# A change to a kernel

A Trainium2 kernel in Tile for eight cores. Each change is traced through the code before it is run; then its result is given, and at the end why.

## The inputs

From the reference program:

~~~python
kernel_name = 'mk_metaformer_d1_conv_nhwc384_1a5eb8'
_drawn_inputs = setup_float32
def setup_float32(seed: int = 0):
    np.random.seed(seed)
    _w = jnp.asarray
    def _rec_inputs():
        import jax
        import jax.numpy as jnp
        _gk = jax.random.key(0)
        x = -0.0005963 + 1.001 * jax.random.normal(jax.random.fold_in(_gk, 1), (8, 32, 32, 384), jnp.float32)
        return x
    x = _rec_inputs()
    def _L0_conv_setup():
        import jax, jax.numpy as jnp
        import numpy as np
        B, H, W, DIM = (8, 32, 32, 384)
        HEAD_DIM = 32
        NUM_HEADS = DIM // HEAD_DIM
        ATTN_DIM = NUM_HEADS * HEAD_DIM
        GP_NUM = 20
        key = jax.random.key(0)
        k1, k2, k3, k4 = jax.random.split(key, 4)
        x = jax.random.normal(k1, (B, H, W, DIM), dtype=jnp.float32)
        W_qkv = jax.random.normal(k2, (DIM, 3 * ATTN_DIM), dtype=jnp.float32) * DIM ** (-0.5)
        gp_w = jax.random.normal(k3, (GP_NUM, DIM), dtype=jnp.float32) * DIM ** (-0.5)
        t_param = jnp.ones((1,), dtype=jnp.float32)
        W_proj = jax.random.normal(k4, (ATTN_DIM, DIM), dtype=jnp.float32) * ATTN_DIM ** (-0.5)
        return {'x': x, 'W_qkv': W_qkv, 'gp_w': gp_w, 't_param': t_param, 'W_proj': W_proj}
    _L0_conv_all = _L0_conv_setup()
    _L0_conv_in = {k: v for k, v in _L0_conv_all.items() if k in ('W_qkv', 'gp_w', 't_param', 'W_proj', )}
    del _L0_conv_all
    def _L0_ffn_setup():
        import jax, jax.numpy as jnp
        import numpy as np
        D_MODEL = 384
        D_FF = 1536
        key = jax.random.key(0)
        k_x, k1, k2, k3, k4 = jax.random.split(key, 5)
        std = 0.02
        return {'x': jax.random.normal(k_x, (16, 2048, D_MODEL), dtype=jnp.float32), 'c_fc_1': std * jax.random.normal(k1, (1536, 32), dtype=jnp.float32), 'c_fc_2': std * jax.random.normal(k2, (1, 12), dtype=jnp.float32), 'c_proj_1': std * jax.random.normal(k3, (32, 1536), dtype=jnp.float32), 'c_proj_2': std * jax.random.normal(k4, (12, 1), dtype=jnp.float32)}
    _L0_ffn_all = _L0_ffn_setup()
    _L0_ffn_in = {k: v for k, v in _L0_ffn_all.items() if k in ('c_fc_1', 'c_fc_2', 'c_proj_1', 'c_proj_2', )}
    del _L0_ffn_all
    return {
        "x": x,
        "L0_conv_W_qkv": _L0_conv_in["W_qkv"],
        "L0_conv_gp_w": _L0_conv_in["gp_w"],
        "L0_conv_t_param": _L0_conv_in["t_param"],
        "L0_conv_W_proj": _L0_conv_in["W_proj"],
        "L0_ffn_c_fc_1": _L0_ffn_in["c_fc_1"],
        "L0_ffn_c_fc_2": _L0_ffn_in["c_fc_2"],
        "L0_ffn_c_proj_1": _L0_ffn_in["c_proj_1"],
        "L0_ffn_c_proj_2": _L0_ffn_in["c_proj_2"],
    }
def setup_float32(seed=0):
    import zlib
    import numpy as np
    out = dict(_drawn_inputs(seed))
    spreads = {}
    factors = {'L0_conv_gp_w': 8.0,
     'L0_ffn_c_fc_1': 8.0,
     'L0_ffn_c_fc_2': 8.0,
     'L0_ffn_c_proj_1': 8.0,
     'L0_ffn_c_proj_2': 8.0}
    for name, (base, spread) in spreads.items():
        noise = np.random.default_rng([zlib.crc32(name.encode()), seed]).standard_normal(out[name].shape)
        drawn = base * np.exp(spread * noise) if base else spread * noise
        out[name] = jnp.asarray(drawn.astype(out[name].dtype))
    for name, factor in factors.items():
        out[name] = (out[name] * factor).astype(out[name].dtype)
    return out
def setup_inputs():
    return {k: jnp.asarray(v).astype(jnp.bfloat16) for k, v in setup_float32(0).items()}
~~~

## The kernel

This version passes the check below. Lines that stand in the diff are not repeated here, as marked.

~~~python
from concourse import mybir
from concourse.masks import make_identity
from concourse.replica_groups import get_cc_xor_peer_info
BF = mybir.dt.bfloat16
F32 = mybir.dt.float32
AF = mybir.ActivationFunctionType
ALU = mybir.AluOpType
AX = mybir.AxisListType
NH = 12
# ... lines 10 to 72 stand in the diff
        nc.vector.reciprocal(rt[:], tf[:, 2:3])
        mv = sb.tile([128, NT, 2], F32, name="mv")
        rstd = sb.tile([128, NT], F32, name="rstd")
# ... lines 76 to 313 stand in the diff
                rank = arm.logical % 8
                if rank == 0:
# ... lines 316 to 329 stand in the diff
                    peer = get_cc_xor_peer_info(arm.logical, rank, node_id_4=arm.node_id_4)
                    for c in range(4):
                        ts = slice(2 * c, 2 * c + 2)
                        cc.remote_dma(outg[:, rank, ts, :], osb[:, ts, :], remote_sem=cc.sems[c], pid=peer.peer_pid,
                                      routing_id=peer.peer_routing_id, dma_engine_mask=peer.peer_dma_mask)
~~~

## The check

Each version is built for the chip and then run in the instruction-level simulator with its race detector on. The run must end, and the outputs must be finite and agree with the reference within bounds. A version can fail by a data race, a semaphore race, a deadlock, NaN or inf, wrong values, a read of memory that it has not written, or a refusal by the build. The simulator fills memory that was never written with NaN and refuses most reads of bytes that still belong to an earlier tile. Tile gives a tile its slot at its first write; tiles of one tag take their slots in the order in which the code first writes them, while other ready work may be reordered; a deadlock over slots is found when the kernel is built. The race detector takes semaphore waits and drains, with what follows from them, as order. Queue order serves between TensorE's matmuls and transposes, except in the row-tile case below; on another engine it does not order a compute instruction's write after an earlier compute instruction's read, whatever the distance. It also counts as data races, when nothing orders them, two engines on one PSUM bank and 32-partition quadrant, reads included; two matmuls from different row tiles of one tiling mode into one bank and quadrant; and two Pool instructions in which different Q7 cores both read or both write the same 16 partitions, the cores being counted from each operand's start partition. A wait on an engine's compute instruction covers its earlier compute instructions. Most reads of SBUF or PSUM bytes last written under another tensor's name are refused, padding included.

## Change 1, to the kernel above

~~~diff
--- before.py
+++ after.py
@@ -10,63 +10,62 @@
 NT = 8
 GP = 20
 SCALE = 32.0 ** -0.5
-LEAD = 4
+LEAD0 = 12
+LEAD = 14
+EARLY = 10
 def input_shard_spec():
     return {"x": (("core_a", "core_b", "hbm"), None, None, None)}
 def kernel(tc, ins, outs):
     nc = tc.nc
     x = ins["x"]
     out = outs[0]
-    sb = tc.sbuf_pool(name="sb", bufs=1)
-    ps = tc.psum_pool(name="ps", bufs=2)
-    with sb as sb, ps as ps, tc.sbuf_pool(name="wk", bufs=2) as wk:
-        def psm(dt=F32, name="m"):
-            return ps.tile([128, 512 if dt == F32 else 1024], dt, name=name, tag="m", bufs=2)
-        def pss(name="s"):
-            return ps.tile([128, 512], F32, name=name, tag="s", bufs=2)
-        def psg(dt=F32, name="g"):
-            return ps.tile([128, 1024 if dt == F32 else 2048], dt, name=name, tag="g", bufs=2)
-        xsb = sb.tile([128, NT, 384], BF, name="xsb")
+    with tc.sbuf_pool(name="sb", bufs=1) as sb, tc.psum_pool(name="ps", bufs=2) as ps, \
+            tc.sbuf_pool(name="wk", bufs=2) as wk:
+        def pst(tag, dt=F32):
+            n = 1024 if tag == "g" else 512
+            return ps.tile([128, n if dt == F32 else 2 * n], dt, name="ps_" + tag, tag=tag,
+                           bufs=2 if tag in "sg" else 1)
+        xsb = sb.tile([128, NT, 416], BF, name="xsb")
         xv = x[0].rearrange("h w c -> (h w) c").rearrange("(t p) c -> p t c", p=128)
+        tp = sb.tile([128, 1], BF, name="tp")
+        wx = sb.tile([128, 3, 1184], BF, name="wx")
+        gpin = sb.tile([GP, NH, 32], BF, name="gpin")
+        wpx = sb.tile([128, NH, 416], BF, name="wpx")
+        f1 = sb.tile([128, 12, 32], BF, name="f1")
+        p1 = sb.tile([32, 1536], BF, name="p1")
+        c2 = sb.tile([32, 12], BF, name="c2")
+        c2p = sb.tile([128, 12], BF, name="c2p")
         for t2 in range(4):
             eng = nc.sync if t2 % 2 == 0 else nc.scalar
-            eng.dma_start(out=xsb[:, 2 * t2:2 * t2 + 2, :], in_=xv[:, 2 * t2:2 * t2 + 2, :])
-        wx = sb.tile([128, 3, 1184], BF, name="wx")
+            eng.dma_start(out=xsb[:, 2 * t2:2 * t2 + 2, 0:384], in_=xv[:, 2 * t2:2 * t2 + 2, :])
+        nc.scalar.dma_start(out=tp[:], in_=ins["L0_conv_t_param"][:].unsqueeze(0).broadcast_to([128, 1]))
         nc.sync.dma_start(out=wx[:, :, 0:1152], in_=ins["L0_conv_W_qkv"].rearrange("(k p) c -> p k c", p=128))
-        gpin = sb.tile([GP, NH, 32], BF, name="gpin")
         nc.scalar.dma_start(out=gpin[:], in_=ins["L0_conv_gp_w"][:, :].flatten().rearrange("(h g d) -> g h d", h=NH, g=GP))
-        tp = sb.tile([128, 1], BF, name="tp")
-        nc.scalar.dma_start(out=tp[:], in_=ins["L0_conv_t_param"][:].unsqueeze(0).broadcast_to([128, 1]))
-        wpx = sb.tile([128, NH, 416], BF, name="wpx")
+        nc.sync.dma_start(out=c2[:], in_=ins["L0_ffn_c_fc_2"][:, :].broadcast_to([32, 12]))
+        nc.sync.dma_start(out=c2p[:], in_=ins["L0_ffn_c_proj_2"].rearrange("e o -> o e").broadcast_to([128, 12]))
         for q in range(4):
             nc.sync.dma_start(out=wpx[32 * q:32 * q + 32, :, 0:384],
                               in_=ins["L0_conv_W_proj"].rearrange("(h d) c -> d h c", d=32))
-        f1 = sb.tile([128, 12, 32], BF, name="f1")
         nc.sync.dma_start(out=f1[:], in_=ins["L0_ffn_c_fc_1"].rearrange("(i p) j -> p i j", p=128))
-        p1 = sb.tile([32, 1536], BF, name="p1")
         nc.sync.dma_start(out=p1[:], in_=ins["L0_ffn_c_proj_1"][:, :])
-        c2 = sb.tile([32, 12], BF, name="c2")
-        nc.sync.dma_start(out=c2[:], in_=ins["L0_ffn_c_fc_2"][:, :].broadcast_to([32, 12]))
-        c2p = sb.tile([32, 12], BF, name="c2p")
-        nc.sync.dma_start(out=c2p[:], in_=ins["L0_ffn_c_proj_2"].rearrange("e o -> o e").broadcast_to([32, 12]))
         ident = sb.tile([128, 128], BF, name="ident")
         make_identity(nc, ident[:])
+        mhalf = sb.tile([128, 4], F32, name="mhalf")
+        nc.gpsimd.memset(mhalf[:], -0.5)
         ones = sb.tile([128, 1], BF, name="ones")
-        nc.gpsimd.memset(ones[:], 1.0)
-        epst = sb.tile([128, 2], F32, name="epst")
-        nc.gpsimd.memset(epst[:, 0:1], 1e-6)
-        nc.gpsimd.memset(epst[:, 1:2], 1e-5)
+        nc.vector.memset(ones[:], 1.0)
         bd = sb.tile([128, 3, 4, GP], BF, name="bd")
-        nc.gpsimd.memset(bd[:], 0.0)
+        nc.vector.memset(bd[:], 0.0)
         gwt = sb.tile([128, NT, NH, 32], BF, name="gwt")
-        nc.gpsimd.memset(gwt[:], 0.0)
+        nc.gpsimd.memset(gwt[:, :, :, GP:32], 0.0)
         gwzt = sb.tile([128, 2, NT, 32], BF, name="gwzt")
-        nc.gpsimd.memset(gwzt[:], 0.0)
+        nc.gpsimd.memset(gwzt[:, :, :, GP:32], 0.0)
         tf = sb.tile([128, 4], F32, name="tf")
         nc.vector.tensor_scalar(tf[:, 0:1], tp[:], -1.0, None, ALU.mult)
         nc.vector.tensor_tensor(tf[:, 1:2], tp[:], tf[:, 0:1], ALU.min)
         nc.scalar.activation(tf[:, 1:2], tf[:, 1:2], AF.Exp)
         nc.scalar.activation(tf[:, 1:2], tf[:, 1:2], AF.Ln, bias=1.0)
+        nc.scalar.activation(tf[:, 3:4], tf[:, 1:2], AF.Exp)
         nc.vector.tensor_scalar(tf[:, 0:1], tp[:], 0.0, None, ALU.max)
         nc.vector.tensor_tensor(tf[:, 2:3], tf[:, 0:1], tf[:, 1:2], ALU.add)
         rt = sb.tile([128, 1], F32, name="rt")
@@ -76,238 +75,398 @@
         std = sb.tile([128, NT], F32, name="std")
         xh = sb.tile([128, NT, 384], BF, name="xh")
         for t in range(NT):
-            st = wk.tile([128, 6], F32, name="st")
-            nc.vector.bn_stats(st[:], xsb[:, t, :])
+            st = wk.tile([128, 6], F32, name="st", bufs=4)
+            nc.vector.bn_stats(st[:], xsb[:, t, 0:384])
             nc.vector.bn_aggr(mv[:, t, :], st[:])
-            if t % 2 == 1:
-                a = slice(t - 1, t + 1)
-                nc.scalar.activation(rstd[:, a], mv[:, a, 1], AF.Ln, bias=epst[:, 0:1])
-                nc.scalar.activation(std[:, a], rstd[:, a], AF.Exp, scale=0.5)
-                nc.scalar.activation(rstd[:, a], rstd[:, a], AF.Exp, scale=-0.5)
-                for u in (t - 1, t):
-                    nc.vector.tensor_scalar(xh[:, u, :], xsb[:, u, :], mv[:, u, 0:1], rstd[:, u:u + 1],
+            if t % 4 == 3:
+                a = slice(t - 3, t + 1)
+                nc.gpsimd.tensor_scalar(rstd[:, a], mv[:, a, 1], 1e-6, None, ALU.add)
+                nc.gpsimd.tensor_tensor(rstd[:, a], rstd[:, a], mhalf[:, 0:4], ALU.pow)
+                for u in range(t - 3, t + 1):
+                    nc.vector.tensor_scalar(xh[:, u, :], xsb[:, u, 0:384], mv[:, u, 0:1], rstd[:, u:u + 1],
                                             ALU.subtract, ALU.mult)
+        nc.vector.reciprocal(std[:], rstd[:])
         xT = sb.tile([128, 3, 1024], BF, name="xT")
         for kc in range(3):
-            p = psm(BF, "xTp")
+            p = pst(["s", "s", "z"][kc], BF)
             for t in range(NT):
                 nc.tensor.transpose(p[:, t * 128:(t + 1) * 128], xh[:, t, kc * 128:(kc + 1) * 128], ident[:])
-            (nc.vector.tensor_copy if kc != 1 else nc.scalar.copy)(xT[:, kc, :], p[:])
-        pg = psm(BF, "gpp")
+            if kc == 1:
+                nc.scalar.copy(xT[:, kc, :], p[:])
+            else:
+                nc.vector.tensor_copy(xT[:, kc, :], p[:])
+        pg = pst("p", BF)
         for Q in range(3):
             nc.tensor.transpose(pg[:, Q * 32:Q * 32 + GP], gpin[:, 4 * Q:4 * Q + 4, :].rearrange("g h d -> g (h d)"),
                                 ident[0:GP, 0:GP])
-        for Q in range(3):
-            for j in range(4):
-                nc.vector.tensor_copy(bd[32 * j:32 * j + 32, Q, j, :], pg[32 * j:32 * j + 32, Q * 32:Q * 32 + GP])
-        qkT = sb.tile([128, 3, 2, 1024], BF, name="qkT", tag="big12", bufs=1)
-        def qk_proj(Q):
-            for w in range(2):
-                p = psg(name="qkp")
-                for half in range(2):
-                    for kc in range(3):
-                        nc.tensor.matmul(p[:, half * 512:half * 512 + 512],
-                                         lhsT=wx[:, kc, w * 384 + Q * 128:w * 384 + Q * 128 + 128],
-                                         rhs=xT[:, kc, half * 512:half * 512 + 512],
-                                         start=(kc == 0), stop=(kc == 2))
-                if w == 0:
-                    nc.scalar.copy(qkT[:, Q, w, :], p[:])
-                else:
-                    nc.vector.tensor_copy(qkT[:, Q, w, :], p[:])
+        for j in range(4):
+            r = slice(32 * j, 32 * j + 32)
+            nc.vector.tensor_copy(bd[r, :, j, :], pg[r, 0:96].rearrange("p (q g) -> p q g", q=3)[:, :, 0:GP])
+        qkT = sb.tile([128, 3328], F32, name="qkT", tag="big", bufs=1)
+        qkv_ = qkT[:].bitcast(BF)[:, 0:6144].rearrange("p (q w n) -> p q w n", q=3, w=2)
+        def qk_half(Q, w, half, tag, eng, p=None, po=0):
+            if p is None:
+                p = pst(tag)
+            for kc in range(3):
+                nc.tensor.matmul(p[:, po:po + 512], lhsT=wx[:, kc, w * 384 + Q * 128:w * 384 + Q * 128 + 128],
+                                 rhs=xT[:, kc, half * 512:half * 512 + 512], start=(kc == 0), stop=(kc == 2))
+            d = qkv_[:, Q, w, half * 512:half * 512 + 512]
+            if eng == "a":
+                nc.scalar.copy(d, p[:, po:po + 512])
+            else:
+                nc.vector.tensor_copy(d, p[:, po:po + 512])
         E = {}
         Z = {}
         GT = {}
+        GZ = {}
+        D = {}
+        PVP = {}
+        VV = {}
+        rz = sb.tile([128, NH, NT], F32, name="rz")
         gwT = sb.tile([128, 3, 1024], BF, name="gwT")
         vsb = sb.tile([128, NT, 384], BF, name="vsb")
         outT = sb.tile([128, NH, 256], BF, name="outT")
-        def e_tile(h, mt):
+        def s_half(h, mt, half):
             Q, j = h // 4, h % 4
             r = slice(32 * j, 32 * j + 32)
-            e = wk.tile([128, 1024], BF, name="E", tag="E", bufs=26)
-            E[h, mt] = e
+            if half == 0:
+                E[h, mt] = wk.tile([128, 1024], BF, name="E", tag="E", bufs=25)
+            p = pst("s")
+            nc.tensor.matmul(p[:], lhsT=qkv_[r, Q, 1, mt * 128:mt * 128 + 128],
+                             rhs=qkv_[r, Q, 0, half * 512:half * 512 + 512], start=True, stop=True)
+            nc.scalar.activation(E[h, mt][:, half * 512:half * 512 + 512], p[:], AF.Exp, scale=SCALE)
+        def z_part(h, mt):
             if mt == 0:
-                Z[h] = psm(name="Z")
-            for half in range(2):
-                p = pss()
-                nc.tensor.matmul(p[:], lhsT=qkT[r, Q, 1, mt * 128:mt * 128 + 128],
-                                 rhs=qkT[r, Q, 0, half * 512:half * 512 + 512], start=True, stop=True)
-                nc.scalar.activation(e[:, half * 512:half * 512 + 512], p[:], AF.Exp, scale=SCALE)
+                Z[h] = pst("z")
             for nt in range(NT):
-                nc.tensor.matmul(Z[h][:, nt:nt + 1], lhsT=e[:, nt * 128:nt * 128 + 128], rhs=ones[:],
+                nc.tensor.matmul(Z[h][:, nt:nt + 1], lhsT=E[h, mt][:, nt * 128:nt * 128 + 128], rhs=ones[:],
                                  start=(mt == 0 and nt == 0), stop=(mt == NT - 1), skip_group_check=True)
-        def z_chain(h):
-            Q, j = h // 4, h % 4
-            rz = wk.tile([128, NT], F32, name="rz")
-            nc.vector.reciprocal(rz[:], Z[h][:, 0:NT])
+        def z_rec(h):
+            nc.vector.reciprocal(rz[:, h, :], Z[h][:, 0:NT])
             gz = gwzt[:, h % 2, :, :]
-            nc.gpsimd.tensor_tensor(gz[:, :, 0:GP], gwt[:, :, h, 0:GP], rz[:].unsqueeze(2).to_broadcast([128, NT, GP]),
-                                    ALU.mult)
-            p = psm(BF, "gzp")
+            nc.gpsimd.tensor_tensor(gz[:, :, 0:GP], gwt[:, :, h, 0:GP],
+                                    rz[:, h, :].unsqueeze(2).to_broadcast([128, NT, GP]), ALU.mult)
+        def z_tr(h):
+            j = h % 4
             r = slice(32 * j, 32 * j + 32)
+            p = pst("s", BF)
             for nt in range(NT):
-                nc.tensor.transpose(p[r, nt * 128:nt * 128 + 128], gz[:, nt, :], ident[:])
-            g = wk.tile([128, 1024], BF, name="gzT", bufs=2)
-            nc.scalar.copy(g[r, :], p[r, :])
-            GT[h] = g
-        D = {}
-        def m_tile(h, mt):
+                nc.tensor.transpose(p[r, nt * 128:nt * 128 + 128], gwzt[:, h % 2, nt, :], ident[:])
+            GT[h] = wk.tile([128, 1024], BF, name="gzT", bufs=2)
+            nc.scalar.copy(GT[h][r, :], p[r, :])
+        def g_half(h, mt, half):
             Q, j = h // 4, h % 4
             r = slice(32 * j, 32 * j + GP)
+            if half == 0:
+                GZ[h, mt] = pst("g")
+            nc.tensor.matmul(GZ[h, mt][:, half * 512:half * 512 + 512], lhsT=gwT[r, Q, mt * 128:mt * 128 + 128],
+                             rhs=GT[h][r, half * 512:half * 512 + 512], start=True, stop=True)
+        def ttr(h, mt):
             if mt == 0:
-                D[h] = wk.tile([128, NT], F32, name="D", bufs=2)
-            p = psg()
-            for half in range(2):
-                nc.tensor.matmul(p[:, half * 512:half * 512 + 512], lhsT=gwT[r, Q, mt * 128:mt * 128 + 128],
-                                 rhs=GT[h][r, half * 512:half * 512 + 512], start=True, stop=True)
+                D[h] = wk.tile([128, NT], F32, name="D", bufs=3)
             e = E[h, mt]
-            nc.vector.tensor_tensor_reduce(out=e[:], in0=p[:], in1=e[:], scale=1.0, scalar=0.0, op0=ALU.mult,
+            nc.vector.tensor_tensor_reduce(out=e[:], in0=GZ[h, mt][:], in1=e[:], scale=1.0, scalar=1e-8, op0=ALU.mult,
                                            op1=ALU.add, accum_out=D[h][:, mt:mt + 1])
-        def pv(h):
-            rd = wk.tile([128, NT], F32, name="rd", bufs=2)
-            nc.vector.tensor_scalar(rd[:], D[h][:], 1e-8, None, ALU.add)
-            nc.vector.reciprocal(rd[:], rd[:])
-            vv = wk.tile([128, NT, 32], BF, name="vv", bufs=2)
-            nc.gpsimd.tensor_tensor(vv[:], vsb[:, :, 32 * h:32 * h + 32], rd[:].unsqueeze(2).to_broadcast([128, NT, 32]),
-                                    ALU.mult)
-            p = psm(name="pv")
-            for mt in range(NT):
-                for q in range(4):
-                    nc.tensor.matmul(p[32 * q:32 * q + 32, 0:256], lhsT=vv[:, mt, :],
-                                     rhs=E[h, mt][:, q * 256:q * 256 + 256], start=(mt == 0), stop=(mt == NT - 1),
-                                     tile_position=(0, 32 * q), skip_group_check=True)
-            nc.scalar.copy(outT[:, h, :], p[:, 0:256])
-        def gw_logits(Q):
-            for t in range(NT):
-                pl = psm(name="lg")
-                nc.tensor.matmul(pl[:, 0:80], lhsT=qkT[:, Q, 0, t * 128:t * 128 + 128], rhs=bd[:, Q, :, :].rearrange("p j g -> p (j g)"),
-                                 start=True, stop=True)
-                lg = wk.tile([128, 4, GP], BF, name="lge")
-                nc.scalar.activation(lg[:].rearrange("p j g -> p (j g)"), pl[:, 0:80], AF.Exp, scale=rt[:])
-                s = wk.tile([128, 4], F32, name="lgs")
-                nc.vector.reduce_sum(s[:], lg[:], axis=AX.X)
-                nc.vector.reciprocal(s[:], s[:])
-                nc.gpsimd.tensor_tensor(gwt[:, t, 4 * Q:4 * Q + 4, 0:GP], lg[:], s[:].unsqueeze(2).to_broadcast([128, 4, GP]),
-                                        ALU.mult)
-            p = psm(BF, "gwp")
+        def vprep(h, a, b):
+            rd = wk.tile([128, NT], F32, name="rd", bufs=3)
+            n = b - a
+            nc.vector.reciprocal(rd[:, 0:n], D[h][:, a:b])
+            vv = wk.tile([128, 4, 32], BF, name="vv", bufs=3)
+            nc.gpsimd.tensor_tensor(vv[:, 0:n, :], vsb[:, a:b, 32 * h:32 * h + 32],
+                                    rd[:, 0:n].unsqueeze(2).to_broadcast([128, n, 32]), ALU.mult)
+            for m in range(a, b):
+                VV[h, m] = vv[:, m - a, :]
+        def pv(h, mt):
+            if mt == 0:
+                PVP[h] = pst("p")
+            for q in range(4):
+                nc.tensor.matmul(PVP[h][32 * q:32 * q + 32, 0:256], lhsT=VV[h, mt],
+                                 rhs=E[h, mt][:, q * 256:q * 256 + 256], start=(mt == 0), stop=(mt == NT - 1),
+                                 tile_position=(0, 32 * q), skip_group_check=True)
+        def pv_evac(h):
+            nc.scalar.copy(outT[:, h, :], PVP[h][:, 0:256])
+        LGE = {}
+        def lg_part(Q, half, p=None, po=0):
+            if p is None:
+                p = pst("s")
+            for u in range(4):
+                t = 4 * half + u
+                nc.tensor.matmul(p[:, po + u * 80:po + u * 80 + 80], lhsT=qkv_[:, Q, 0, t * 128:t * 128 + 128],
+                                 rhs=bd[:, Q, :, :].rearrange("p j g -> p (j g)"), start=True, stop=True,
+                                 skip_group_check=True)
+            lg = wk.tile([128, 16, GP], BF, name="lge")
+            nc.scalar.activation(lg[:].rearrange("p a g -> p (a g)"), p[:, po:po + 320], AF.Exp, scale=rt[:])
+            LGE[Q, half] = lg
+        gsum = sb.tile([128, 3, 2, 16], F32, name="gsum")
+        def lg_norm(Q, half):
+            lg = LGE[Q, half]
+            s = gsum[:, Q, half, :]
+            nc.vector.reduce_sum(s, lg[:], axis=AX.X)
+            nc.vector.reciprocal(s, s)
+            nc.gpsimd.tensor_tensor(gwt[:, 4 * half:4 * half + 4, 4 * Q:4 * Q + 4, 0:GP],
+                                    lg[:].rearrange("p (t j) g -> p t j g", t=4),
+                                    s.rearrange("p (t j) -> p t j", t=4).unsqueeze(3).to_broadcast([128, 4, 4, GP]), ALU.mult)
+        def lg_tr(Q, eng):
+            p = pst("s", BF)
             for t in range(NT):
                 nc.tensor.transpose(p[:, t * 128:t * 128 + 128],
                                     gwt[:, t, 4 * Q:4 * Q + 4, :].rearrange("p j g -> p (j g)"), ident[:])
-            nc.vector.tensor_copy(gwT[:, Q, :], p[:])
+            if eng == "a":
+                nc.scalar.copy(gwT[:, Q, :], p[:])
+            else:
+                nc.vector.tensor_copy(gwT[:, Q, :], p[:])
         K1 = sb.tile([32, 32, 12], BF, name="K1")
-        K2 = sb.tile([32, 32, 12], BF, name="K2")
+        K2 = sb.tile([128, 32, 12], BF, name="K2")
+        cs = sb.tile([32, 1], F32, name="cs")
         nc.gpsimd.affine_select(out=K1[:], in_=c2[:].unsqueeze(1).to_broadcast([32, 32, 12]), pattern=[[-1, 32], [0, 12]],
                                 compare_op=ALU.is_equal, fill=0.0, base=0, channel_multiplier=1)
-        nc.gpsimd.affine_select(out=K2[:], in_=c2p[:].unsqueeze(1).to_broadcast([32, 32, 12]), pattern=[[-1, 32], [0, 12]],
-                                compare_op=ALU.is_equal, fill=0.0, base=0, channel_multiplier=1)
-        cs = sb.tile([32, 1], F32, name="cs")
-        nc.vector.reduce_sum(cs[:], c2[:], axis=AX.X)
-        nc.vector.tensor_scalar(cs[:], cs[:], 1.0 / 384.0, None, ALU.mult)
-        nc.vector.tensor_scalar(K1[:], K1[:], cs[:], None, ALU.subtract)
-        pm = psm(BF, "pm")
-        for kc in range(3):
-            nc.tensor.transpose(pm[:, kc * 32:kc * 32 + 32], K1[:].rearrange("p j e -> p (j e)")[:, kc * 128:kc * 128 + 128],
-                                ident[0:32, 0:32])
-        nc.vector.tensor_copy(wx[:, :, 1152:1184], pm[:, 0:96].rearrange("p (k j) -> p k j", k=3))
-        seq = [(h, mt) for h in range(NH) for mt in range(NT)]
-        state = {"e": 0}
-        def emit_e(n):
-            while state["e"] < min(n, len(seq)):
-                h, mt = seq[state["e"]]
-                e_tile(h, mt)
-                state["e"] += 1
-                if mt == NT - 1:
-                    z_chain(h)
-        qk_proj(0)
-        gw_logits(0)
-        xm = sb.tile([128, NT, 32], F32, name="xm")
-        for t in range(NT):
-            p = psm(name="vp")
+        def make_m():
+            nc.vector.reduce_sum(cs[:], c2[:], axis=AX.X)
+            nc.vector.tensor_scalar(cs[:], cs[:], 1.0 / 384.0, None, ALU.mult)
+            nc.vector.tensor_scalar(K1[:], K1[:], cs[:], None, ALU.subtract)
+            pm = pst("p", BF)
             for kc in range(3):
-                nc.tensor.matmul(p[:, 0:416], lhsT=xT[:, kc, t * 128:t * 128 + 128], rhs=wx[:, kc, 768:1184],
-                                 start=(kc == 0), stop=(kc == 2))
-            nc.vector.tensor_copy(vsb[:, t, :], p[:, 0:384])
-            nc.vector.tensor_scalar(xm[:, t, :], p[:, 384:416], std[:, t:t + 1], None, ALU.mult)
-        qk_proj(1)
-        qk_proj(2)
-        gw_logits(1)
-        gw_logits(2)
-        f1T = sb.tile([32, 1536], BF, name="f1T")
-        pf = psg(BF, "pf")
-        for i in range(12):
-            nc.tensor.transpose(pf[0:32, i * 128:i * 128 + 128], f1[:, i, :], ident[:])
-        nc.vector.tensor_copy(f1T[:], pf[0:32, 0:1536])
+                nc.tensor.transpose(pm[:, kc * 32:kc * 32 + 32],
+                                    K1[:].rearrange("p j e -> p (j e)")[:, kc * 128:kc * 128 + 128], ident[0:32, 0:32])
+            nc.vector.tensor_copy(wx[:, :, 1152:1184], pm[:, 0:96].rearrange("p (k j) -> p k j", k=3))
+        p = pst("g")
+        qk_half(0, 0, 0, None, "a", p, 0)
+        qk_half(0, 0, 1, None, "v", p, 512)
+        p = pst("g")
+        qk_half(0, 1, 0, None, "a", p, 0)
+        qk_half(0, 1, 1, None, "v", p, 512)
+        make_m()
+        def e_full(e):
+            h, mt = divmod(e, NT)
+            s_half(h, mt, 0)
+            s_half(h, mt, 1)
+            if e >= 1:
+                z_part(*divmod(e - 1, NT))
+        for e in range(0, 5):
+            e_full(e)
+        lgp = pst("g")
+        for half in range(2):
+            lg_part(0, half, lgp, 512 * half)
+        for half in range(2):
+            lg_norm(0, half)
+        for t2 in range(4):
+            p = pst("g")
+            for u in range(2):
+                t = 2 * t2 + u
+                for kc in range(3):
+                    nc.tensor.matmul(p[:, u * 512:u * 512 + 416], lhsT=xT[:, kc, t * 128:t * 128 + 128],
+                                     rhs=wx[:, kc, 768:1184], start=(kc == 0), stop=(kc == 2))
+            pv3 = p[:].rearrange("p (u c) -> p u c", u=2)
+            nc.vector.tensor_copy(vsb[:, 2 * t2:2 * t2 + 2, :], pv3[:, :, 0:384])
+            for u in range(2):
+                t = 2 * t2 + u
+                nc.vector.tensor_scalar(xsb[:, t, 384:416], pv3[:, u, 384:416], std[:, t:t + 1], None, ALU.mult)
+            if t2 == 0:
+                lg_tr(0, "v")
+            e_full(5 + t2)
+        z_rec(0)
+        e_full(9)
+        z_tr(0)
+        for e in range(10, LEAD0):
+            e_full(e)
+        f1T = sb.tile([64, 6, 128], BF, name="f1T")
         p1T = sb.tile([128, 12, 32], BF, name="p1T")
-        pf2 = psm(BF, "pf2")
-        for i in range(12):
-            nc.tensor.transpose(pf2[:, i * 32:i * 32 + 32], p1[:, i * 128:i * 128 + 128], ident[0:32, 0:32])
-        nc.vector.tensor_copy(p1T[:].rearrange("p i j -> p (i j)"), pf2[:, 0:384])
-        def wpm(hs):
-            for h in hs:
-                pw = psm(BF, "wpT")
+        WPT = wk.tile([128, 3, 384], BF, name="wpT", bufs=1)
+        def x_f1():
+            p = pst("s", BF)
+            for k in range(6):
+                nc.tensor.transpose(p[0:64, k * 128:k * 128 + 128], f1[:, 2 * k:2 * k + 2, :].rearrange("p i j -> p (i j)"),
+                                    ident[:])
+            nc.scalar.copy(f1T[:].rearrange("p k i -> p (k i)"), p[0:64, 0:768])
+        def x_p1():
+            p = pst("s", BF)
+            for i in range(12):
+                nc.tensor.transpose(p[:, i * 32:i * 32 + 32], p1[:, i * 128:i * 128 + 128], ident[0:32, 0:32])
+            nc.scalar.copy(p1T[:].rearrange("p i j -> p (i j)"), p[:, 0:384])
+        def x_wpt(kc):
+            p = pst("s", BF)
+            for h in range(NH):
+                nc.tensor.transpose(p[:, h * 32:h * 32 + 32], wpx[0:32, h, kc * 128:kc * 128 + 128], ident[0:32, 0:32])
+            nc.scalar.copy(WPT[:, kc, :], p[:, 0:384])
+        def x_wpm():
+            p = pst("s")
+            for h in range(NH):
                 for kc in range(3):
-                    nc.tensor.transpose(pw[:, kc * 128:kc * 128 + 128], wpx[:, h, kc * 128:kc * 128 + 128], ident[:])
-                wt = wk.tile([128, 3, 128], BF, name="wt")
-                nc.scalar.copy(wt[:].rearrange("p k c -> p (k c)"), pw[:, 0:384])
-                pw2 = psm(name="wpM")
-                for kc in range(3):
-                    nc.tensor.matmul(pw2[:, 0:32], lhsT=wt[:, kc, :], rhs=wx[:, kc, 1152:1184], start=(kc == 0), stop=(kc == 2))
-                nc.scalar.copy(wpx[:, h, 384:416], pw2[:, 0:32])
-        wpm(range(NH))
-        emit_e(8 + LEAD)
-        for h in range(NH):
-            for mt in range(NT):
-                m_tile(h, mt)
-                emit_e(8 * h + mt + 8 + LEAD + 1)
-            pv(h)
-        t32 = sb.tile([128, NT, 384], F32, name="t32", tag="big12", bufs=1)
-        yr = sb.tile([128, NT, 32], F32, name="yr")
+                    nc.tensor.matmul(p[:, h * 32:h * 32 + 32],
+                                     lhsT=WPT[:, kc, 32 * h:32 * h + 32].unsqueeze(1).to_broadcast([128, 4, 32]),
+                                     rhs=wx[:, kc, 1152:1184], start=(h == 0 and kc == 0), stop=(kc == 2), skip_group_check=True)
+            nc.scalar.copy(wpx[:, :, 384:416], p[:, 0:384].rearrange("p (h j) -> p h j", h=NH))
+        def x_k2():
+            for r in range(4):
+                rr = slice(32 * r, 32 * r + 32)
+                nc.gpsimd.affine_select(out=K2[rr], in_=c2p[rr].unsqueeze(1).to_broadcast([32, 32, 12]),
+                                        pattern=[[-1, 32], [0, 12]], compare_op=ALU.is_equal, fill=0.0, base=0,
+                                        channel_multiplier=1)
+        dummy = sb.tile([128, 1], F32, name="dummy")
+        t32 = {}
+        def x_gelu_table():
+            nc.scalar.activation(dummy[:], tf[:, 3:4], AF.Gelu)
+        PA = {}
+        def x_proj(pair, part):
+            ts = [(0, 2), (4, 6), (1, 3), (5, 7)][pair]
+            if not t32:
+                t32["t"] = sb.tile([128, 3328], F32, name="t32", tag="big", bufs=1)
+            if part == 0:
+                for t in ts:
+                    PA[t] = pst("s")
+            for h in range(5 * part, 5 * part + 5):
+                for t in ts:
+                    q = t // 2
+                    nc.tensor.matmul(PA[t][:, 0:416], lhsT=outT[32 * q:32 * q + 32, h, (t % 2) * 128:(t % 2) * 128 + 128],
+                                     rhs=wpx[32 * q:32 * q + 32, h, :], start=(h == 0), stop=False, skip_group_check=True)
+            if part == 1:
+                for t in ts:
+                    nc.tensor.matmul(PA[t][:, 0:416], lhsT=ident[:], rhs=xsb[:, t, :], start=False, stop=True,
+                                     skip_group_check=True)
+                    nc.scalar.copy(t32["t"][:, t * 416:t * 416 + 416], PA[t][:, 0:416])
+        extras = {}
+        def add(s, f, *a):
+            extras.setdefault(s, []).append((f, a))
+        sidx = 2
+        for w in range(2):
+            for half in range(2):
+                add(sidx, qk_half, 1, w, half, "s", "a")
+                sidx += 2
+        add(10, lg_part, 1, 0)
+        add(11, lg_part, 1, 1)
+        add(12, lg_norm, 1, 0)
+        add(13, lg_norm, 1, 1)
+        add(16, lg_tr, 1, "v")
+        sidx = 20
+        for w in range(2):
+            for half in range(2):
+                add(sidx, qk_half, 2, w, half, "s", "a")
+                sidx += 3
+        add(34, lg_part, 2, 0)
+        add(35, lg_part, 2, 1)
+        add(36, lg_norm, 2, 0)
+        add(37, lg_norm, 2, 1)
+        add(41, lg_tr, 2, "v")
+        add(44, x_k2)
+        add(49, x_f1)
+        add(51, x_p1)
+        add(57, x_wpt, 0)
+        add(59, x_wpt, 1)
+        add(61, x_wpt, 2)
+        add(65, x_wpm)
+        add(84, x_gelu_table)
+        for pair in range(4):
+            add(85 + 2 * pair, x_proj, pair, 0)
+            add(86 + 2 * pair, x_proj, pair, 1)
+        NS = NH * NT
+        emitted = LEAD0
+        zdone = LEAD0 - 2
+        later = {}
+        def at(s, f, *a):
+            later.setdefault(s, []).append((f, a))
+        with tc.manual_schedule():
+            for s in range(NS + 4):
+                want = min(NS, LEAD0 + s + 1 + min(LEAD - LEAD0, (s + 1) // 2))
+                es = list(range(emitted, want))
+                emitted = max(emitted, want)
+                if s < NS:
+                    h, mt = divmod(s, NT)
+                    for half in range(2):
+                        if es:
+                            s_half(*divmod(es[0], NT), half)
+                        g_half(h, mt, half)
+                    for e in es[1:]:
+                        for half in range(2):
+                            s_half(*divmod(e, NT), half)
+                    ttr(h, mt)
+                    if mt == 3:
+                        at(s + 1, vprep, h, 0, 4)
+                        for m in range(4):
+                            at(s + 3 + m // 2, pv, h, m)
+                    if mt == 7 and h < NH - 1:
+                        at(s + 1, vprep, h, 4, 8)
+                        for m in range(4):
+                            at(s + 3 + m // 2, pv, h, 4 + m)
+                        at(s + 5, pv_evac, h)
+                    if h == NH - 1 and mt in (5, 6, 7):
+                        a = {5: 4, 6: 6, 7: 7}[mt]
+                        at(s + 1, vprep, h, a, mt + 1)
+                        for m in range(a, mt + 1):
+                            at(s + 2, pv, h, m)
+                        if mt == 7:
+                            at(s + 2, pv_evac, h)
+                while zdone + 1 < NS and (zdone + 1 <= emitted - 3 or emitted == NS):
+                    zdone += 1
+                    zh, zm = divmod(zdone, NT)
+                    z_part(zh, zm)
+                    if zm == NT - 1:
+                        at(s + 1, z_rec, zh)
+                        at(s + 3, z_tr, zh)
+                    if emitted == NS and zdone < NS - 1:
+                        break
+                for f, a in later.pop(s, []):
+                    f(*a)
+                for f, a in extras.pop(s, []):
+                    f(*a)
+        assert not later and not extras, (later, extras)
+        tt = t32["t"]
         mv2 = sb.tile([128, NT, 2], F32, name="mv2")
         rs2 = sb.tile([128, NT], F32, name="rs2")
-        yb = sb.tile([128, NT, 32], BF, name="yb")
-        yT = sb.tile([32, 1024], BF, name="yT")
-        zT = sb.tile([32, 1024], BF, name="zT")
+        yb = sb.tile([128, NT, 2, 32], BF, name="yb")
+        yT = sb.tile([64, 1024], BF, name="yT")
+        zT = sb.tile([128, 1024], BF, name="zT")
         osb = xh
         outg = sb.tile([128, 8, NT, 384], BF, name="outg")
-        for t in range(NT):
-            q = t // 2
-            p = psm(name="prj") if t % 2 else pss(name="prj2")
-            for h in range(NH):
-                nc.tensor.matmul(p[:, 0:416], lhsT=outT[32 * q:32 * q + 32, h, (t % 2) * 128:(t % 2) * 128 + 128],
-                                 rhs=wpx[32 * q:32 * q + 32, h, :], start=(h == 0), stop=(h == NH - 1))
-            nc.vector.tensor_tensor(t32[:, t, :], p[:, 0:384], xsb[:, t, :], ALU.add)
-            nc.vector.tensor_tensor(yr[:, t, :], p[:, 384:416], xm[:, t, :], ALU.add)
-            st = wk.tile([128, 6], F32, name="st")
-            nc.vector.bn_stats(st[:], t32[:, t, :])
-            nc.vector.bn_aggr(mv2[:, t, :], st[:])
-        nc.scalar.activation(rs2[:], mv2[:, :, 1], AF.Ln, bias=epst[:, 1:2])
-        nc.scalar.activation(rs2[:], rs2[:], AF.Exp, scale=-0.5)
-        py = psm(BF, "py")
-        for t in range(NT):
-            nc.vector.tensor_scalar(yb[:, t, :], yr[:, t, :], rs2[:, t:t + 1], None, ALU.mult)
-            nc.tensor.transpose(py[0:32, t * 128:t * 128 + 128], yb[:, t, :], ident[:])
-        nc.vector.tensor_copy(yT[:], py[0:32, :])
-        for c in range(4):
+        def t_proj(c):
+            pp = []
+            for t in (2 * c, 2 * c + 1):
+                q = t // 2
+                p = pst("s")
+                for h in range(EARLY, NH):
+                    nc.tensor.matmul(p[:, 0:416], lhsT=outT[32 * q:32 * q + 32, h, (t % 2) * 128:(t % 2) * 128 + 128],
+                                     rhs=wpx[32 * q:32 * q + 32, h, :], start=(h == EARLY), stop=(h == NH - 1))
+                tv = tt[:, t * 416:t * 416 + 416]
+                nc.vector.tensor_tensor(tv, p[:, 0:416], tv, ALU.add)
+                st = wk.tile([128, 6], F32, name="st", bufs=4)
+                nc.vector.bn_stats(st[:], tv[:, 0:384])
+                nc.vector.bn_aggr(mv2[:, t, :], st[:])
+            a = slice(2 * c, 2 * c + 2)
+            nc.gpsimd.tensor_scalar(rs2[:, a], mv2[:, a, 1], 1e-5, None, ALU.add)
+            nc.gpsimd.tensor_tensor(rs2[:, a], rs2[:, a], mhalf[:, 0:2], ALU.pow)
+            py = pst("z", BF)
+            for t in (2 * c, 2 * c + 1):
+                nc.vector.tensor_scalar(yb[:, t, :, :], tt[:, t * 416 + 384:t * 416 + 416].unsqueeze(1).to_broadcast([128, 2, 32]),
+                                        rs2[:, t:t + 1], None, ALU.mult)
+                nc.tensor.transpose(py[0:64, (t % 2) * 128:(t % 2) * 128 + 128], yb[:, t, :, :].rearrange("p r j -> p (r j)"),
+                                    ident[:])
+            nc.vector.tensor_copy(yT[:, c * 256:c * 256 + 256], py[0:64, 0:256])
+        def t_ffn(c):
             cc_ = slice(c * 256, c * 256 + 256)
-            pz = psm(name="pz")
-            for i4 in range(3):
-                p = psg(name="fg")
-                for i in range(4):
-                    ii = i4 * 4 + i
-                    nc.tensor.matmul(p[:, i * 256:i * 256 + 256], lhsT=f1T[:, ii * 128:ii * 128 + 128], rhs=yT[:, cc_],
-                                     start=True, stop=True)
-                hT = wk.tile([128, 1024], BF, name="hT", bufs=3)
-                nc.scalar.activation(hT[:], p[:], AF.Gelu)
-                for i in range(4):
-                    ii = i4 * 4 + i
-                    nc.tensor.matmul(pz[0:32, 0:256], lhsT=p1T[:, ii, :], rhs=hT[:, i * 256:i * 256 + 256],
-                                     start=(ii == 0), stop=(ii == 11))
-            nc.scalar.copy(zT[:, cc_], pz[0:32, 0:256])
-            for u in range(2):
-                t = 2 * c + u
-                po = pss(name="po")
+            pz = pst("p")
+            for u in range(3):
+                p = pst("g")
+                for b in range(2):
+                    for r in range(2):
+                        nc.tensor.matmul(p[:, r * 512 + b * 256:r * 512 + b * 256 + 256],
+                                         lhsT=f1T[32 * r:32 * r + 32, 2 * u + b, :], rhs=yT[32 * r:32 * r + 32, cc_],
+                                         start=True, stop=True, skip_group_check=True)
+                hT = wk.tile([128, 2, 2, 256], BF, name="hT", bufs=3)
+                nc.scalar.activation(hT[:].rearrange("p r b n -> p (r b n)"), p[:], AF.Gelu)
+                for r in range(2):
+                    for b in range(2):
+                        w = 2 * r + b
+                        nc.tensor.matmul(pz[32 * w:32 * w + 32, 0:256], lhsT=p1T[:, 2 * (2 * u + b) + r, :], rhs=hT[:, r, b, :],
+                                         start=(u == 0), stop=(u == 2), tile_position=(0, 32 * w), skip_group_check=True)
+            nc.vector.tensor_copy(zT[:, cc_], pz[:, 0:256])
+            for t in (2 * c, 2 * c + 1):
+                po = pst("s")
                 nc.tensor.matmul(po[:, 0:384], lhsT=zT[:, t * 128:t * 128 + 128], rhs=K2[:].rearrange("p j e -> p (j e)"),
                                  start=True, stop=True)
-                nc.vector.tensor_tensor(osb[:, t, :], po[:, 0:384], t32[:, t, :], ALU.add)
+                nc.vector.tensor_tensor(osb[:, t, :], po[:, 0:384], tt[:, t * 416:t * 416 + 384], ALU.add)
+        for c in range(4):
+            t_proj(c)
+        for c in range(4):
+            t_ffn(c)
         ov = out.rearrange("b h w c -> b (h w) c").rearrange("b (t p) c -> b p t c", p=128)
         with tc.collective(replica_groups=[list(range(8))], shared_outs=[outg[:]], sems=4) as cc:
             for arm in tc.SwitchCoreId([mybir.EngineType.Pool, mybir.EngineType.SP]):
@@ -316,14 +475,12 @@
                     cc.wait_entry_barrier(synchronizes=[])
                     for c in range(4):
                         ts = slice(2 * c, 2 * c + 2)
-                        nc.sync.dma_start(out=ov[0, :, ts, :], in_=osb[:, ts, :])
-                    for c in range(4):
-                        ts = slice(2 * c, 2 * c + 2)
                         inc = 0
                         for r in range(1, 8):
                             me = get_cc_xor_peer_info(arm.logical ^ r, r, node_id_4=arm.node_id_4)
                             inc += bin(me.peer_dma_mask).count("1")
                         cc.wait_inc(cc.sems[c], inc, acquire=[outg[:, r, ts, :] for r in range(1, 8)])
+                        nc.sync.dma_start(out=ov[0, :, ts, :], in_=osb[:, ts, :])
                         for r in range(1, 8):
                             nc.sync.dma_start(out=ov[r, :, ts, :], in_=outg[:, r, ts, :])
                 else:
~~~

### Trace

1. Hunks in order.
 - Constants: `LEAD0 = 12`, `LEAD = 14`, `EARLY = 10`.
 - PSUM tags become s (2 x 1 bank), g (2 x 2 banks), z (1), p (1). `xsb` widens to 416, `c2p` and `K2` to 128 partitions. `mhalf` replaces `epst`; memsets move.
 - Layer norm uses Pool `pow`. `qkT` becomes an F32 tile viewed as BF, tag "big".
 - The attention loop is split into parts placed by step in `tc.manual_schedule()`. The E ring is 25 deep.
 - Early projection goes into `t32` (tag "big"). The FFN is tiled by rows and columns.
 - The rank 0 output store moves into the receive loop.

2. PSUM space: s takes 2, g takes 4, z and p one each: 8 banks, an exact fit. A BF tile of 1024 fills one bank.

3. SBUF space, bytes per partition. `outg` 49152 + E 25 x 2048 = 51200 gives 100352. Adding `xsb` 6656, `wx` 7104, `wpx` 9984, `gwt`, `xh`, `xT`, `gwT`, `vsb`, `outT` at 6144 each, "big" 13312, `hT` 6144, `gzT` 4096, `yT` and `zT` 4096, `p1` 3072, `WPT` 2304, `f1T` 1536, `lge` 1280 and the small tiles gives about 205000. The limit is about 208 KiB, so it fits by more than 5 KiB.

4. First reads. `gwt` and `gwzt` now have only `[.., GP:32]` zeroed. Columns 0:20 are written by `lg_norm` and `z_rec` before `lg_tr` and `z_tr`. `xsb[:, t, 384:416]` is written from `pv3` before `x_proj` reads `xsb[:, t, :]`. `wx[.., 1152:1184]` comes from `make_m` before the V loop. `t32` columns are written by `nc.scalar.copy` before `t_proj`. No unwritten bytes are found.

5. E ring. At step s>=3 `want` is s+15, so the newest tile is s+14 and needs the slot of s-11. Tile 8h is read by `pv` at step 8h+6 and its slot is wanted at 8h+11; tile 8h+7 is read at 8h+11 and wanted at 8h+18. Both readers come first, so the ring holds.

6. Row tiles in one bank. `s_half` and `g_half` use one row tile per bank. `x_proj` gives each t its own bank. `t_ffn` writes `p[:, r * 512 + b * 256 ...]`, so row tile r has bank r. `pv` and `pz` use column tiles with K=128. `x_wpm` sets `start` once; later heads use disjoint columns whose bits are clear, so they overwrite first and then add, as the Trainium skill's PSUM page describes.

7. Tag z, one slot. `z_part(1,7)` (index 15) runs at s=3 and queues `z_rec(1)` for s=4. At s=4 the while loop calls `z_part(2,0)` before `later.pop`. Does this stop? Z[2] on TensorE waits for `z_rec(1)` on VectorE, which does not need Z[2]. Per engine this resolves. Only a schedule holding one order across all engines would stop here.

8. Tag s at the tail. At s=80 `emitted` is 95 and `zdone` 92; at 81 `emitted` is 96 and `zdone` 93; at 82 it is 94; at 83 it is 95, so `z_tr(11)` lands at s=86. `x_proj(0,0)` at s=85 fills both s slots with PA[0] and PA[2]. At s=86 `later` runs before `extras`, so `z_tr(11)` is written before `x_proj(0,1)`, whose copies release the slots. Both are TensorE work. If manual order were strict on that engine, this would be a cycle. `x_proj(0,1)` needs no new s slot and does not read GT[11]; with ready work free to move ahead, it drains the slots and `z_tr(11)` follows. What `tc.manual_schedule()` fixes is not printed, so this remains possible, not shown.

9. Pool core assignment. `x_k2` runs at s=44: `nc.gpsimd.affine_select(out=K2[rr], in_=c2p[rr]...` with rr starting at 0, 32, 64, 96. Counted from the start partition, the r=1 instruction puts cores 0 and 1 on partitions 32-63; r=2 puts them on 64-95, r=3 on 96-127.

10. Neighbours on Pool at s=44. Step 43 is h=5, mt=3, so `at(s + 1, vprep, h, 0, 4)` places a 128-partition `nc.gpsimd.tensor_tensor` on `vv` at 44. There `emitted` at 43 is 58 and `zdone` 55, so `z_rec(6)` also falls at 44 with a 128-partition Pool multiply. In both, cores 2 and 3 read and write partitions 32-63.

11. Is there a wait between them? `x_k2` reads only `c2p`, loaded by an early sync DMA, and writes `K2`, a bufs=1 tile with no previous user. Neither names `vv`, `vsb`, `gwzt`, `gwt` or `rz`. A dependency tracker working on bytes has no edge from the `vprep` or `z_rec` multiply to the selects. The DMA wait, if any, covers nothing on Pool. The GPSIMD page of the Trainium skill says program order does not hold cores back: core 0 may begin the next instruction while core 2 is still in the last one. So core 0 (K2, partitions 32-47) and core 2 (`vv`, partitions 32-47) both write, and both read, the same 16 partitions. When nothing orders them, the check counts that as a data race.

12. Does moving the selects help? Ready work may shift `x_k2`, yet its neighbours remain whole-width Pool instructions (`gwzt`, `vv`, `gwt` multiplies). The instructions after it also start at partition 0 and wait on VectorE results unrelated to K2. Before the change the K2 select started at partition 0 with 32 partitions, so core and partitions agreed; the offset starts are new.

13. Remaining places. `yT` holds two 32-row copies matching `f1T` rows 32r. Pool `pow` uses SBUF F32 operands only. In `x_wpm` the broadcast lhsT replicates the 32 rows into four quadrants, matching `wpx`. At rank 0, `osb` stores after each wait move the same bytes. Values appear right.

14. Weighing. The build-time slot cycle of step 8 would come first but depends on an unprinted rule, and the stated freedom of ready work resolves it. The offset Pool selects meet whole-width Pool work, on the printed lines. The forecast is a data race at `x_k2`, with a slot deadlock as the second possibility.

Verdict before the run: it fails with a data race (chance of passing: 27 in 100).

### Result

The version was refused by the build.

~~~text
AssertionError: matmul: the stationary operand (lhsT) lowers to [[1152, 128], [0, 4], [1, 32]], which must be a [K, M] pattern with exactly one free dimension (got 3 dims including the partition dim); slice or rearrange lhsT so its free dims merge (the compiler back end: "RHS AP can only have one free dimension")
~~~

## Trying a fix

The message refuses a matmul whose stationary operand has three dimensions. WPT is [128, 3, 384], so its partition step is 3 x 384 = 1152. In `x_wpm`, `unsqueeze(1).to_broadcast([128, 4, 32])` adds [0, 4] before [1, 32]; a zero step cannot merge with a unit step. The change introduced this lhsT to copy each head's 32 rows into four quadrants of `p`. Step 13 accepted it for its values alone. A repair must fill all four quadrants from an operand with one free dimension. Four column-tiled matmuls do so, as `pv` does, each using the plain 32-column slice with K = 128. The other printed stationary views are plain slices or adjacent dimensions that merge, such as the pair of `f1` blocks.

~~~diff
--- before.py
+++ after.py
@@ -293,7 +293,9 @@
             for h in range(NH):
                 for kc in range(3):
-                    nc.tensor.matmul(p[:, h * 32:h * 32 + 32],
-                                     lhsT=WPT[:, kc, 32 * h:32 * h + 32].unsqueeze(1).to_broadcast([128, 4, 32]),
-                                     rhs=wx[:, kc, 1152:1184], start=(h == 0 and kc == 0), stop=(kc == 2), skip_group_check=True)
+                    for q in range(4):
+                        nc.tensor.matmul(p[32 * q:32 * q + 32, h * 32:h * 32 + 32],
+                                         lhsT=WPT[:, kc, 32 * h:32 * h + 32], rhs=wx[:, kc, 1152:1184],
+                                         start=(h == 0 and kc == 0), stop=(kc == 2),
+                                         tile_position=(0, 32 * q), skip_group_check=True)
             nc.scalar.copy(wpx[:, :, 384:416], p[:, 0:384].rearrange("p (h j) -> p h j", h=NH))
         def x_k2():
~~~

The operand becomes [1152, 128], [1, 32], so the refusal goes. Matmuls in `x_wpm` rise from 36 to 144 with no added space. Each quadrant gets one start, and later heads use columns whose bits are clear, so sums stay right. The refusal came before scheduling and simulation, so two faults may show now: the Pool race of step 11 at `x_k2`, which is the likelier, and the slot cycle of step 8. A pass is less likely than not. Chance of passing: 36 in 100.

The patched version deadlocked.

~~~text
concourse.bass_interp.DeadlockException: Deadlock detected!
Tile ps_s_3060 (needed by I-3061, InstMatmult from kernel.py::154) is waiting for a slot of tag 's' of pool 'ps' (bufs=2); all of that tag's slots are held by ps_s_3035, ps_s_3036.
If the tiles on a line above must be live at the same time, raise bufs= for their tag or give some of them another tag.
Core 0, ins I-3062, InstMatmult from kernel.py::154 deadlocked waiting for instruction I-3061, InstMatmult from kernel.py::154 to start in instruction I-3062
Core 0, ins I-3063, InstMatmult from kernel.py::154 deadlocked waiting for instruction I-3061, InstMatmult from kernel.py::154 to start in instruction I-3063
Core 0, ins I-3065, InstMatmult from kernel.py::154 deadlocked waiting for instruction I-3062, InstMatmult from 
~~~

### A second try, on top of the first

The first fault is gone; the cycle of step 8, which the build refusal hid, now shows. Line 154 is the transpose in `z_tr`. `ps_s_3060` is the tile of `z_tr(11)` at s=86, and the likely holders `ps_s_3035` and `ps_s_3036` are PA[0] and PA[2] from `x_proj(0,0)` at 85. Their release needs `x_proj(0,1)`, queued behind `z_tr(11)` because `later` precedes `extras`. TensorE keeps that order here. The change's start at 85 sets it off. Moving every projection part one step later puts `z_tr(11)` before the first PA tile; no s-tile request then falls between a pair's parts. Step 11's offset Pool selects would come next, so VectorE builds the same K2 from `ident` and `c2p`: row 32r+i keeps only j=i.

~~~diff
--- before.py
+++ after.py
@@ -302,7 +302,6 @@
             for r in range(4):
                 rr = slice(32 * r, 32 * r + 32)
-                nc.gpsimd.affine_select(out=K2[rr], in_=c2p[rr].unsqueeze(1).to_broadcast([32, 32, 12]),
-                                        pattern=[[-1, 32], [0, 12]], compare_op=ALU.is_equal, fill=0.0, base=0,
-                                        channel_multiplier=1)
+                nc.vector.tensor_tensor(K2[rr], ident[rr, rr].unsqueeze(2).to_broadcast([32, 32, 12]),
+                                        c2p[rr].unsqueeze(1).to_broadcast([32, 32, 12]), ALU.mult)
         dummy = sb.tile([128, 1], F32, name="dummy")
         t32 = {}
@@ -359,6 +358,6 @@
         add(84, x_gelu_table)
         for pair in range(4):
-            add(85 + 2 * pair, x_proj, pair, 0)
-            add(86 + 2 * pair, x_proj, pair, 1)
+            add(86 + 2 * pair, x_proj, pair, 0)
+            add(87 + 2 * pair, x_proj, pair, 1)
         NS = NH * NT
         emitted = LEAD0
~~~

At s=86 `z_tr(11)` takes an s slot before PA[0]; its copy frees it for PA[2]. The last part runs at 93, inside the 100 steps, and reads heads below 10, evacuated by 84. `qkT` has its last read at 81. K2 products with 0 and 1 are exact, both inputs start in one quadrant, and no offset Pool instruction remains. No space is added. A later slot cycle or an unseen race in the tail is the remaining risk. Chance of passing: 73 in 100.

The patched version passed the check.

The run confirms that the whole patch cures both reported faults: it passes the check, though it was not run on a chip. The projection parts give up their start at step 85. The K2 rewrite gives up the four Pool selects and was not tested alone. "Step 11's offset Pool selects would come next" is not shown, since neither failing run reported a Pool race. The printed lines show no further place to mend.

## Why change 1 failed

The first rule comes from the build: lhsT must be a `[K, M]` pattern with exactly one free dimension. Before the change, transposing all 128 partitions of `wpx` gave the plain `wt[:, kc, :]`.

The second is about slots: inside `tc.manual_schedule()` the run held TensorE to the code's order, so a tile may not wait for a slot whose release needs later TensorE work. The old code had no manual schedule and projected after its attention loop.

On a chip. The build refuses this version, so no program exists and nothing reaches a chip.

The trace in hindsight. Step 13 went wrong. It said that "the broadcast lhsT replicates the 32 rows into four quadrants" and took the operand as legal from its values. Step 6 was right about the `start` flag and the disjoint columns of `x_wpm`, but it did not look at the operand's pattern.

Step 8 found the second fault and named its cycle, then left it open by assuming that ready work was free to move ahead. The run after the first patch deadlocked there. Step 14 discounted the cycle for the same reason. Step 7's order across engines did not stop that run, which fits its reading per engine.

Steps 9 to 12 forecast a Pool race on `x_k2`. They numbered cores correctly from the start partition. The verdict drawn from them in step 14 was still wrong, since the build refused the version before any race could be looked for. No run reported that race: the first failing version was never simulated, the second stopped at the deadlock, and the patched version no longer contains the selects. Its pass neither proves nor refutes the forecast.

To carry over. When a change feeds a matmul's lhsT through `unsqueeze(...).to_broadcast(...)`, write out its step and count pairs and see whether the free dimensions merge into one; correct values do not make the pattern legal. In a manual schedule, also check that no tile waits for a slot whose release needs work placed later on the same engine.
